# A change to a kernel

A Trainium2 kernel in raw Bass. Each change is traced through the code before it is run; then its result is given, and at the end why.

## The inputs

From the reference program:

~~~python
kernel_name = 'mk_adaln_ffn_d2_seqx_r4_6dad5e'
~~~

The reference program's inputs, by name, type and shape:

~~~text
x: float32 [8, 256, 1024]
itok_B_0_7: int32 [8]
itok_B_0_23: int32 [8]
L0_cond_W: float32 [1024, 1024]
L0_cond_Wr: float32 [8, 1024]
L0_cond_A: float32 [8, 16, 1024]
L0_cond_B: float32 [8, 1024, 16]
L0_ffn_route_w: float32 [8, 1024]
L0_ffn_A: float32 [8, 16, 1024]
L0_ffn_Bw: float32 [8, 1024, 16]
L1_cond_W: float32 [1024, 1024]
L1_cond_b: float32 [1024]
L1_cond_lora_As: float32 [32, 1024, 16]
L1_cond_lora_Bs: float32 [32, 16, 1024]
L1_ffn_W_base: float32 [1024, 1024]
L1_ffn_b_base: float32 [1024]
L1_ffn_W_router: float32 [8, 1024]
L1_ffn_A: float32 [8, 16, 1024]
L1_ffn_B: float32 [8, 1024, 16]
~~~

## The kernel

This version passes the check below. Parts that the changes do not touch are left out, as marked.

~~~python
from contextlib import ExitStack
import concourse.bass as bass
from concourse import mybir
P = 128
F32 = mybir.dt.float32
F32R = mybir.dt.float32r
U32 = mybir.dt.uint32
I32 = mybir.dt.int32
ALU = mybir.AluOpType
ACT = mybir.ActivationFunctionType
def adaln_ffn(nc, x, lang_ids, slot_ids, W0, Wr0, A0c, B0, route_w, A0f, Bw, W1, b1, lora_As, lora_Bs,
              Wb, b_base, W_router, A1, B1, out):
    NB, SEQ, D = x.shape
    T = NB * SEQ
    NT = T // P
    TPB = SEQ // P
    K = D // P
    E, R, _ = A0c.shape
    ER = E * R
    RC = E + ER
    C0C = ER + E + RC
    MC = RC + D
    MW = MC + R
    ZC = R + RC
    HALF = D // 2
    PART = MW // 3
    Y_OF = [(0, PART - ZC), (PART - ZC, PART), (2 * PART - ZC, PART)]
    LANG_BIAS = 5.0
    GROUPS = [(0, 3), (3, 3), (6, 2)]
# ... lines 30 to 32 left out
    fe_hi_dram = nc.dram_tensor("fe_hi_dram", (P + 1, MC), F32, kind="Internal").ap()
    fe_lo_dram = nc.dram_tensor("fe_lo_dram", (P + 1, MC), F32, kind="Internal").ap()
    b1_dram = nc.dram_tensor("b1_dram", (P, D), F32, kind="Internal").ap()
    x1_dram = nc.dram_tensor("x1_dram", (P, D), F32, kind="Internal").ap()
    ctx = ExitStack()
    with ctx:
        def sb(name, shape, dt=F32, where=None):
            return (where or ctx).enter_context(nc.sbuf_tensor(name, shape, dt))
        def sem(name):
            return ctx.enter_context(nc.semaphore(name))
# ... lines 43 to 50 left out
        ws_hi = [sb(f"ws_hi{i}", [P, D], F32R) for i in range(2)]
        ws_lo = [sb(f"ws_lo{i}", [P, D], F32R) for i in range(2)]
# ... lines 53 to 55 left out
        ids = sb("ids", [1, 2 * NB], I32)
# ... lines 57 to 63 left out
        hg, wh, wz = sb("hg", [P, ER]), sb("wh", [P, ER]), sb("wz", [P, ER])
# ... lines 65 to 67 left out
        def gate_tiles(n):
            return dict(lg=sb(f"lg{n}", [P, E]), mx=sb(f"mx{n}", [P, 8]), ix=sb(f"ix{n}", [P, 8], U32),
                        ixf=sb(f"ixf{n}", [P, 2]), ex=sb(f"ex{n}", [P, 1]), den=sb(f"den{n}", [P, 1]),
                        w=sb(f"w{n}", [P, 2]), ga=sb(f"ga{n}", [P, E]), gb=sb(f"gb{n}", [P, E]),
                        g=sb(f"g{n}", [P, E]))
        G0, G1, GT = gate_tiles("c"), gate_tiles("f"), gate_tiles("t")
        with ExitStack() as first:
            wraw = [sb(f"wraw{i}", [P, D], where=first) for i in (0, 1)] + wraw_late
            R0T = sb("R0T", [P, K, 2 * RC], F32R, first)
            R0Thi, R0Tlo = R0T[:, :, 0:RC], R0T[:, :, RC:2 * RC]
            a0f, a0c = sb("a0f", [P, D], where=first), sb("a0c", [P, D], where=first)
            routers = sb("routers", [E, 2, D], where=first)
            b0raw, bwraw = sb("b0raw", [P, D], where=first), sb("bwraw", [P, D], where=first)
            bw_j, b1_j = sb("bw_j", [P, D], where=first), sb("b1_j", [P, D], where=first)
            b0hi, b0lo = sb("b0hi", [P, D], F32R, first), sb("b0lo", [P, D], F32R, first)
            xin_first, x1_first = sb("xin_first", [P, D], where=first), sb("x1_first", [P, D], where=first)
            xT_first = [sb("xThi_first", [P, D], F32R, first), sb("xTlo_first", [P, D], F32R, first)]
        with ExitStack() as before_m:
            sb("below_b_acc", [P, (K - 1) * MW + R], where=before_m)
            b_acc = sb("b_acc", [P, MC], where=before_m)
        Mhi = sb("Mhi", [P, K, MW], F32R)
        Mlo = sb("Mlo", [P, K, MW], F32R)
        with ExitStack() as second:
            WbThi, WbTlo = sb("WbThi", [P, K, MC], F32R, second), sb("WbTlo", [P, K, MC], F32R, second)
        B1Thi, B1Tlo = ws_hi[0], ws_lo[0]
# ... lines 93 to 98 left out
        banks = ctx.enter_context(nc.psum_tensor("banks", [P, 8, 512], F32))
        pm = [banks[:, i, :] for i in range(3)]
        p0, pt = banks[:, 3, :], banks[:, 4, :]
        big = [banks[:, 5 + i, :] for i in range(3)]
        pt_h1, pt_hg, pt_wz, pt_wh = (pt[:, P * i:P * (i + 1)] for i in range(4))
# ... lines 104 to 107 left out
        ids_in, lang_in, brow_in, bbase_in = sem("ids_in"), sem("lang_in"), sem("brow_in"), sem("bbase_in")
        a0f_in, a0c_in, r0_in = sem("a0f_in"), sem("a0c_in"), sem("r0_in")
        b0_in, bw_in, b1_in = sem("b0_in"), sem("bw_in"), sem("b1_in")
        bw_j_ready, b1_j_ready, b1_stored = sem("bw_j_ready"), sem("b1_j_ready"), sem("b1_stored")
        x1_stored = sem("x1_stored")
        wr0_in, a1_in, r1_in, bs_in = (sem(n) for n in ("wr0_in", "a1_in", "r1_in", "bs_in"))
        x0_in = sem("x0_in")
        wraw_in = [sem(f"wraw_in{i}") for i in range(4)]
        unit_done, unit_hi, unit_lo = sem("unit_done"), sem("unit_hi"), sem("unit_lo")
# ... lines 117 to 120 left out
        fe_done, fe_hi, fe_lo, fe_stored = sem("fe_done"), sem("fe_hi"), sem("fe_lo"), sem("fe_stored")
        bcol_turned, bcol_ready, acc_step = sem("bcol_turned"), sem("bcol_ready"), sem("acc_step")
        bias_done, brow_hi, brow_lo = sem("bias_done"), sem("brow_hi"), sem("brow_lo")
        w1_hi, w1_lo = sem("w1_hi"), sem("w1_lo")
        m_done, m_hi, m_lo = sem("m_done"), sem("m_hi"), sem("m_lo")
# ... lines 126 to 134 left out
        hg_ready, thg_done, hgT_hi, hgT_lo = sem("hg_ready"), sem("thg_done"), sem("hgT_hi"), sem("hgT_lo")
        z0_done, wh_ready, twh_done = sem("z0_done"), sem("wh_ready"), sem("twh_done")
        whT_hi, whT_lo = sem("whT_hi"), sem("whT_lo")
        xl_done, x1_ready, tx1_done = sem("xl_done"), sem("x1_ready"), sem("tx1_done")
# ... lines 139 to 145 left out
        def rows(t, k):
            return t[:, k * P:(k + 1) * P]
        def turn_rc(a, router, thi, tlo, c0, split, waits, router_first):
            units = []
            for k0, n in GROUPS:
                moves = []
                for j in range(n):
                    ao, ro = (j * RC + E, j * RC) if router_first else (j * RC, j * RC + ER)
                    moves += [(ao, ER, split(a, k0 + j)), (ro, E, split(router, k0 + j))]
                dst = [t[:, k0:k0 + n, c0:c0 + RC] for t in (thi, tlo)]
                units.append((moves, dst, (n * RC, "p (k c) -> p k c", dict(k=n)), 1.0, waits))
            return units
        def strided(t, j):
            return t[:, j::K]
        def by_j(t):
            return t[:, :].rearrange("p (e j r) -> p j e r", e=E, j=K)
        def j_first(t):
            return t[:, :].rearrange("p (j e r) -> p j e r", e=E, j=K)
        def turn_b(src, thi, tlo, scale, waits):
            return [([(i * P, P, rows(src, j0 + i)) for i in range(4)],
                     [t[:, :].rearrange("p (o j) -> p o j", j=K)[:, :, j0:j0 + 4] for t in (thi, tlo)],
                     (512, "p (j o) -> p o j", dict(j=4)), scale, waits) for j0 in (0, 4)]
        units_r0 = turn_rc(a0f, routers[:, 1, :], R0Thi, R0Tlo, 0, strided, [(a0f_in, 16), (r0_in, 16)], True)
        units_a0 = turn_rc(a0c, routers[:, 0, :], C0hi, C0lo, 0, rows, [(a0c_in, 16), (wr0_in, 16)], False)
        units_bw = turn_b(bw_j, BwThi, BwTlo, 1.0, [(bw_j_ready, 1)])
        units_b1 = turn_b(wraw[2], B1Thi, B1Tlo, 2.0, [(wraw_in[2], 16 * 9)])
        units_wb = []
        for o in range(K):
            for k0 in (0, 4):
# ... lines 175 to 178 left out
        units_r1 = turn_rc(a0c, routers[:, 0, :], WbThi, WbTlo, 0, rows, [(a1_in, 16), (r1_in, 16)], True)
        units_bs = [([(i * P, P, rows(bwraw, k0 + i)) for i in range(4)],
                     [t[:, k0 * P:(k0 + 4) * P] for t in (ws_hi[1], ws_lo[1])],
                     (512, None, {}), 1.0, [(bs_in, 16 * NB)]) for k0 in (0, 4)]
        units_first = units_r0 + units_a0 + units_bw
        units_second = units_wb + units_r1 + units_bs
        NU1 = len(units_first)
        NU2 = NU1 + len(units_second)
        def unit_bank(q):
            return big[q % 3] if q < NU2 else (p0, pt)[q - NU2]
        def psum_of(q, unit):
            width, how, dims = unit[2]
            v = unit_bank(q)[:, 0:width]
            return v.rearrange(how, **dims) if how else v
        def split_of(hi, lo, k):
            return rows(hi, k), rows(lo, k)
        CHUNKS = [(0, 388), (388, 388), (776, MC - 776)]
        M_BANKS = [pm, big]
        c0_sums = [t[:, 0:4 * RC].rearrange("p (k c) -> p k c", k=4) for t in (a0f, x1_first)]
        XT_BANKS, XL_BANKS = big[1:3], big[0:2]
        XT_FIRST, XL_FIRST = pm[0:2], [pm[2], p0]
        X1T_BANKS = [big[2], big[0]]
        X1T_FIRST, XT_SECOND = [p0, pt], pm[1:3]
        def wait_earlier(eng, s, n):
            if not isinstance(n, int) or n > 0:
                eng.wait_ge(s, n)
        @block.sync
        def _(sp):
# ... lines 207 to 209 left out
            def load_b(raw, src, s):
                sp.dma_start(raw[:, :].rearrange("p (e c) -> p e c", e=E),
                             src.rearrange("e (p j) r -> p e (j r)", j=K)).then_inc(s, 16)
            for j in range(K):
                if j >= 4:
                    sp.wait_ge(w0_hi, j - 3)
                    sp.wait_ge(w0_lo, j - 3)
                sp.dma_start(wraw[j % 4][:, :], w0v[:, j, :]).then_inc(wraw_in[j % 4], 16)
                if j == 3:
                    sp.dma_start(routers[:, 0, :], Wr0).then_inc(wr0_in, 16)
                if j == 5:
                    load_b(b0raw, B0, b0_in)
            sp.dma_start(xin_first[:, :], xf[0:P, :]).then_inc(x0_in, 16)
            sp.dma_start(a0c[:, :], A0c.rearrange("e r d -> (e r) d")).then_inc(a0c_in, 16)
            load_b(bwraw, Bw, bw_in)
            sp.dma_start(brow[:, :], b1.rearrange("(k p) -> k p", k=K)).then_inc(brow_in, 16)
            for o in range(K):
                if o < 4:
                    sp.wait_ge(w0_hi, o + 5)
                    sp.wait_ge(w0_lo, o + 5)
                else:
                    sp.wait_ge(unit_done, NU1 + 2 * (o - 4) + 2)
                sp.dma_start(wraw[o % 4][:, :], Wb[o * P:(o + 1) * P, :]).then_inc(wraw_in[o % 4], 16)
                if o == 3:
                    sp.wait_ge(b0_lo, 1)
                    load_b(b0raw, B1, b1_in)
                    sp.wait_ge(unit_done, 6)
                    sp.dma_start(a0c[:, :], A1.rearrange("e r d -> (e r) d")).then_inc(a1_in, 16)
                    sp.dma_start(routers[:, 0, :], W_router).then_inc(r1_in, 16)
            sp.wait_ge(ids_in, 32)
            sp.wait_ge(bw_j_ready, 1)
            for b in range(NB):
                slot = sp.value_load(ids[0:1, NB + b:NB + b + 1], min_val=0, max_val=lora_Bs.shape[0] - 1)
                sp.dma_start(bwraw[b * R:(b + 1) * R, :],
                             lora_Bs[bass.ds(slot, 1), :, :].rearrange("s r d -> (s r) d")).then_inc(bs_in, 16)
            w1v = W1.rearrange("(m p) i -> p m i", p=P)
            for par in range(2):
                sp.wait_ge(unit_done, NU1 + 2 * (6 + par) + 2)
                sp.dma_start(wraw[2 + par][:, :].rearrange("p (m c) -> p m c", m=K),
                             w1v[:, :, par * P:(par + 1) * P]).then_inc(wraw_in[2 + par], 16)
            sp.wait_ge(b1_j_ready, 1)
            sp.dma_start(b1_dram, b1_j[:, :]).then_inc(b1_stored, 16)
            sp.wait_ge(x1_ready, 2)
            sp.dma_start(x1_dram, x1_first[:, :]).then_inc(x1_stored, 16)
            sp.wait_ge(fe_hi, 3)
            sp.wait_ge(fe_lo, 3)
            sp.dma_start(fe_hi_dram[0:P, :], Mhi[:, K - 1, R:MW].bitcast(F32)).then_inc(fe_stored, 16)
            sp.dma_start(fe_lo_dram[0:P, :], Mlo[:, K - 1, R:MW].bitcast(F32)).then_inc(fe_stored, 16)
            sp.wait_ge(acc_step, 1)
            sp.dma_start(b_acc[0:1, RC:MC], b_base.rearrange("(a o) -> a o", a=1)).then_inc(bbase_in, 16)
            with sp.Fori(0, K // 2 - 1) as i:
                for par in range(2):
                    sp.wait_ge(w1_hi, i * 2 + par + 1)
                    sp.wait_ge(w1_lo, i * 2 + par + 1)
                    sp.dma_start(wraw[2 + par][:, :].rearrange("p (m c) -> p m c", m=K),
                                 w1v[:, :, bass.ds((i * 2 + 2 + par) * P, P)]).then_inc(wraw_in[2 + par], 16)
            blocks = [(0, fe_hi_dram), (32, fe_lo_dram), (64, fe_hi_dram)]
            def load_e(b):
                for p, src in blocks:
                    sp.dma_start(Ebuf[p:p + R, :].bitcast(F32), src[bass.ds(b * R, R), 0:RC]).then_inc(e_in, 16)
            def load_f(b):
                for p, src in blocks:
                    sp.dma_start(Fbuf[p:p + R, :].bitcast(F32), src[bass.ds(b * R, R), RC:MC]).then_inc(f_in, 16)
            def load_as(b, guard):
                slot = sp.value_load(ids[0:1, bass.ds(NB + b, 1)], min_val=0, max_val=lora_As.shape[0] - 1)
                src = lora_As[bass.ds(slot, 1), :, :].rearrange("s (k p) r -> p (s k) r", p=P)
                if guard:
                    sp.wait_ge(as_hi, b)
                    sp.wait_ge(as_lo, b)
                sp.dma_start(asraw[:, :, :], src).then_inc(as_in, 16)
            def load_x(t, turn):
                sp.dma_start(xin[turn][:, :], xf[bass.ds(t * P, P), :]).then_inc(x_in[turn], 16)
            sp.wait_ge(w1_hi, K - 1)
            sp.wait_ge(w1_lo, K - 1)
            sp.wait_ge(b1_stored, 16)
            sp.dma_start(wraw[2][:, :], b1_dram).then_inc(wraw_in[2], 16)
            sp.wait_ge(w1_hi, K)
            sp.wait_ge(w1_lo, K)
            sp.wait_ge(x1_stored, 16)
            sp.dma_start(wraw[3][:, :], x1_dram).then_inc(wraw_in[3], 16)
            load_as(0, False)
# ... lines 291 to 326 left out
            for par in range(2):
                slot_dmas(NT - 2 + par, par, NB - 1, True, False)
            sp.wait_ge(y_out, 16 * (NT - 1 + len(Y_OF)))
        @block.gpsimd
        def _(gp):
            gp.memset(ident[:, :], 0.0).then_inc(gp_step, 1)
            gp.wait_ge(gp_step, 1)
            gp.affine_select(out=ident[:, :], in_=ident[:, :], compare_op=ALU.not_equal, fill=1.0,
                             base=0, pattern=[[-1, P]], channel_multiplier=1).then_inc(ident_ready, 1)
            gp.dma_start(ids[0:1, 0:NB], lang_ids.rearrange("(a b) -> a b", a=1)).then_inc(ids_in, 16)
            gp.dma_start(ids[0:1, NB:2 * NB], slot_ids.rearrange("(a b) -> a b", a=1)).then_inc(ids_in, 16)
            gp.dma_start(lang[:, :], lang_ids.rearrange("(a b) -> a b", a=1).broadcast_to([P, NB])).then_inc(lang_in, 16)
            gp.iota(iota[:, :], pattern=[[1, E]], base=0, channel_multiplier=0,
                    allow_small_or_imprecise_dtypes=True).then_inc(gp_step, 1)
            gp.memset(ones[:, :], 1.0).then_inc(gp_step, 1)
            gp.wait_ge(bw_in, 16)
            gp.tensor_copy(j_first(bw_j), by_j(bwraw)).then_inc(bw_j_ready, 1)
            gp.wait_ge(b1_in, 16)
            gp.tensor_copy(j_first(b1_j), by_j(b0raw)).then_inc(b1_j_ready, 1)
            gp.wait_ge(m_done, 3 * K)
            gp.memset(Fbuf[:, :].bitcast(F32), 0.0).then_inc(memsets_done, 1)
        @block.scalar
        def _(act):
            def copy_units(q0, units):
                for q, unit in enumerate(units, q0):
                    act.wait_ge(unit_done, q + 1)
                    act.activation(unit[1][0], psum_of(q, unit), ACT.Copy, scale=unit[3]).then_inc(unit_hi, 1)
            def hi_half(done, nth, dst, src, ready):
                act.wait_ge(done, nth)
                act.activation(dst, src, ACT.Copy).then_inc(ready, 1)
            copy_units(0, units_r0[0:1])
            for j in range(K):
                act.wait_ge(wraw_in[j % 4], 16 * (j // 4 + 1))
                if j >= 2:
                    act.wait_ge(w0_used, j - 1)
                act.activation(ws_hi[j % 2][:, :], wraw[j % 4][:, :], ACT.Copy).then_inc(w0_hi, 1)
                if j == 0:
                    copy_units(1, units_r0[1:3])
                if j == 6:
                    act.wait_ge(b0_in, 16)
                    act.activation(j_first(b0hi), by_j(b0raw), ACT.Copy).then_inc(b0_hi, 1)
            act.wait_ge(w0_used, K)
            for g in range(2):
# ... lines 370 to 378 left out
            def xT_part(t, xT, at=XT_BANKS):
                wait_earlier(act, p0_done, t)
                for h in range(2):
                    hi_half(tx_done, t * 2 + h + 1, xT[0][:, h * HALF:(h + 1) * HALF], at[h][:, :], xT_hi)
            def exp0(t):
                act.wait_ge(max0_ready, t + 1)
                act.activation(G0["ex"][:, :], G0["mx"][:, 0:1], ACT.Exp, bias=G0["mx"][:, 1:2], scale=-1.0)\
                   .then_inc(exp0_ready, 1)
            def exp1(t):
                act.wait_ge(max1_ready, t + 1)
                act.activation(G1["ex"][:, :], G1["mx"][:, 0:1], ACT.Exp, bias=G1["mx"][:, 1:2], scale=-1.0)\
                   .then_inc(exp1_ready, 1)
            def hgT_part(t):
                wait_earlier(act, z0_done, t)
                hi_half(thg_done, t + 1, hgThi[:, :], pt_hg, hgT_hi)
            def whT_part(t):
                wait_earlier(act, xl_done, t * 2)
                hi_half(twh_done, t + 1, whThi[:, :], pt_wh, whT_hi)
            def x1T_part(t, turn, at=X1T_BANKS):
                wait_earlier(act, main_done, t * 3 - 3)
                for h in range(2):
                    hi_half(tx1_done, t * 2 + h + 1, x1T[turn][0][:, h * HALF:(h + 1) * HALF],
                            at[h], x1T_hi)
            def hsT_part(t):
                wait_earlier(act, main_done, t * 3)
                hi_half(ths_done, t + 1, hsT[:, :], pt_h1[0:96, :], hsT_ready)
            def wzT_part(t):
                wait_earlier(act, main_done, t * 3)
                hi_half(twz_done, t + 1, wzThi[:, :], pt_wz, wzT_hi)
            def as_part(b):
                act.wait_ge(as_in, b * 16 + 16)
                wait_earlier(act, h1_done, b * 2)
                act.activation(Mhi[:, :, 0:R], asraw[:, :, :], ACT.Copy).then_inc(as_hi, 1)
            def wb_tiles(o0, o1):
                copy_units(NU1 + 2 * o0, units_wb[2 * o0:2 * o1])
            wb_tiles(0, 1)
            exp0(0)
            wb_tiles(1, 3)
            hgT_part(0)
            wb_tiles(3, 6)
            whT_part(0)
            wb_tiles(6, K)
            copy_units(NU1 + 2 * K, units_r1 + units_bs)
            act.wait_ge(wraw_in[2], 80)
            act.activation(ws_hi[0][:, :], wraw[2][:, :], ACT.Copy).then_inc(w1_hi, 1)
            act.wait_ge(x1_stored, 16)
            for c, (c0, n) in enumerate(CHUNKS):
                act.wait_ge(fe_done, c + 1)
                act.activation(Mhi[:, K - 1, R + c0:R + c0 + n], pm[c][:, 0:n], ACT.Copy, scale=2.0).then_inc(fe_hi, 1)
            act.wait_ge(wraw_in[3], 80)
            act.activation(ws_hi[1][:, :], wraw[3][:, :], ACT.Copy).then_inc(w1_hi, 1)
            act.wait_ge(fe_stored, 32)
            def keep_m(i, par, chunks=range(3)):
                for c in chunks:
                    c0, n = CHUNKS[c]
                    act.wait_ge(m_done, i * 6 + par * 3 + c + 1)
                    act.activation(Mhi[:, bass.ds(i * 2 + par, 1), R + c0:R + c0 + n],
                                   M_BANKS[par][c][:, 0:n].unsqueeze(1), ACT.Copy).then_inc(m_hi, 1)
            with act.Fori(0, K // 2 - 1) as i:
                for par in range(2):
                    keep_m(i, par)
                    act.wait_ge(wraw_in[2 + par], i * 16 + 16 * 6)
                    act.activation(ws_hi[par][:, :], wraw[2 + par][:, :], ACT.Copy).then_inc(w1_hi, 1)
            keep_m(K // 2 - 1, 0)
            copy_units(NU2, units_b1)
            as_part(0)
            for c, (c0, n) in enumerate(CHUNKS):
                act.wait_ge(bias_done, c + 1)
                act.activation(Mhi[0:1, K - 1, R + c0:R + c0 + n], pm[c][0:1, 0:n], ACT.Copy).then_inc(brow_hi, 1)
            act.wait_ge(fe_stored, 64)
            keep_m(K // 2 - 1, 1, (0, 1))
# ... lines 450 to 452 left out
            keep_m(K // 2 - 1, 1, (2,))
            def slot(m, par, b, has_a, has_n):
                if has_a:
                    exp0(m + 1)
# ... lines 457 to 476 left out
        def _(dve):
            def lo(out_, src, hi, scale=1.0):
                return dve.scalar_tensor_tensor(out=out_, in0=src, scalar=scale, in1=hi.bitcast(F32),
                                                op0=ALU.mult, op1=ALU.subtract)
            def lo_units(q0, units):
                for q, unit in enumerate(units, q0):
                    dve.wait_ge(unit_hi, q + 1)
                    lo(unit[1][1], psum_of(q, unit), unit[1][0], unit[3]).then_inc(unit_lo, 1)
# ... lines 485 to 523 left out
            def xT_part(t, xT, at=XT_BANKS):
                for h in range(2):
                    dve.wait_ge(xT_hi, t * 2 + h + 1)
                    s = slice(h * HALF, (h + 1) * HALF)
                    lo(xT[1][:, s], at[h][:, :], xT[0][:, s]).then_inc(xT_lo, 1)
            G_STEPS = 8
            def iota_there():
                dve.wait_ge(gp_step, 2)
            def spread(out_, h, g):
                return dve.tensor_tensor(out_.rearrange("p (e r) -> p e r", e=E), h.rearrange("p (e r) -> p e r", e=E),
                                         g[:, :].unsqueeze(2).broadcast_to([P, E, R]), ALU.mult)
            def gates0(t, b):
                dve.wait_ge(p0_done, t + 1)
                dve.tensor_tensor(G0["lg"][:, :], p0[:, ER:ER + E], bias[:, bass.ds(b * E, E)], ALU.add).then_inc(lg0_ready, 1)
                iota_there()
                dve.wait_ge(lg0_ready, t + 1)
                gates_from(G0, G0["lg"][:, :], t, g0_step, max0_ready, exp0_ready)
                wait_earlier(dve, thg_done, t)
                spread(hg[:, :], p0[:, 0:ER], G0["g"]).then_inc(hg_ready, 1)
            def gates_from(G, logits, t, step, max_ready, exp_ready, meanwhile=None):
                def at(n):
                    dve.wait_ge(step, t * G_STEPS + n)
# ... lines 546 to 567 left out
            def gates1(t, meanwhile):
                dve.wait_ge(z1_done, t + 1)
                dve.tensor_copy(G1["lg"][:, :], pm[0][:, R:R + E]).then_inc(lg1_ready, 1)
                iota_there()
                dve.wait_ge(lg1_ready, t + 1)
                gates_from(G1, G1["lg"][:, :], t, g1_step, max1_ready, exp1_ready, meanwhile)
                wait_earlier(dve, twz_done, t)
                spread(wz[:, :], pm[0][:, R + E:ZC], G1["g"]).then_inc(wz_ready, 1)
            def top1(t):
                TOP = 3
                def at(n):
                    dve.wait_ge(top_step, t * TOP + n)
                z = ER + E
                dve.wait_ge(z0_done, t + 1)
                dve.tensor_copy(GT["lg"][:, :], p0[:, z:z + E]).then_inc(lgt_ready, 1)
                iota_there()
                dve.wait_ge(lgt_ready, t + 1)
                dve.max(GT["mx"][:, :], GT["lg"][:, :]).then_inc(maxt_ready, 1)
                iota_there()
                dve.wait_ge(maxt_ready, t + 1)
                dve.max_index(GT["ix"][:, :], GT["mx"][:, :], GT["lg"][:, :]).then_inc(top_step, 1)
                at(1)
                dve.tensor_copy(GT["ixf"][:, :], GT["ix"][:, 0:2]).then_inc(top_step, 1)
                at(2)
                dve.tensor_scalar(GT["g"][:, :], iota[:, :], GT["ixf"][:, 0:1], GT["mx"][:, 0:1],
                                  ALU.is_equal, ALU.mult).then_inc(top_step, 1)
                at(3)
                wait_earlier(dve, twh_done, t)
                spread(wh[:, :], p0[:, z + E:C0C], GT["g"]).then_inc(wh_ready, 1)
            def hgT_part(t):
                dve.wait_ge(hgT_hi, t + 1)
                lo(hgTlo[:, :], pt_hg, hgThi[:, :]).then_inc(hgT_lo, 1)
            def whT_part(t):
                dve.wait_ge(whT_hi, t + 1)
                lo(whTlo[:, :], pt_wh, whThi[:, :]).then_inc(whT_lo, 1)
            def wzT_part(t):
                dve.wait_ge(wzT_hi, t + 1)
                lo(wzTlo[:, :], pt_wz, wzThi[:, :]).then_inc(wzT_lo, 1)
            def x1_part(t, dst, src, at=XL_BANKS):
                wait_earlier(dve, tx1_done, t * 2 - 2)
                for h in range(2):
                    dve.wait_ge(xl_done, t * 2 + h + 1)
                    s = slice(h * HALF, (h + 1) * HALF)
                    dve.tensor_tensor(dst[:, s], at[h][:, :], src[:, s], ALU.add).then_inc(x1_ready, 1)
            def x1T_part(t, turn, at=X1T_BANKS):
                for h in range(2):
                    dve.wait_ge(x1T_hi, t * 2 + h + 1)
                    s = slice(h * HALF, (h + 1) * HALF)
                    lo(x1T[turn][1][:, s], at[h][:, :], x1T[turn][0][:, s]).then_inc(x1T_lo, 1)
            def hs_part(t):
                dve.wait_ge(h1_done, t + 1)
                wait_earlier(dve, ths_done, t)
                dve.tensor_copy(hs[:, 0:64].rearrange("p (b c) -> p b c", b=2)[:, :, 0:R],
                                pm[0][:, 0:R].unsqueeze(1).broadcast_to([P, 2, R])).then_inc(hs_hi, 1)
                dve.wait_ge(hs_hi, t + 1)
                lo(hs[:, 64:64 + R], pm[0][:, 0:R], hs[:, 0:R]).then_inc(hs_ready, 1)
            def y_part(t, x1_rows, c):
                y0, n = Y_OF[c]
                dve.wait_ge(main_done, t * 3 + c + 1)
                if c == 0:
                    wait_earlier(dve, y_out, t * 16)
                dve.tensor_tensor(ybuf[:, y0:y0 + n], pm[c][:, PART - n:PART], x1_rows[:, y0:y0 + n], ALU.add)\
                   .then_inc(y_ready, 1)
            def as_part(b):
                dve.wait_ge(as_hi, b + 1)
                lo(Mlo[:, :, 0:R], asraw[:, :, :], Mhi[:, :, 0:R]).then_inc(as_lo, 1)
            def wb_tiles(o0, o1):
                lo_units(NU1 + 2 * o0, units_wb[2 * o0:2 * o1])
            dve.wait_ge(bias_step, 3 + NB)
            dve.wait_ge(bcol_turned, 1)
            dve.tensor_copy(bcol[:, :], pt[:, 0:K]).then_inc(bcol_ready, 1)
            wb_tiles(0, 1)
            gates0(0, 0)
            wb_tiles(1, 3)
            hgT_part(0)
            wb_tiles(3, 4)
            top1(0)
            wb_tiles(4, 6)
            whT_part(0)
            wb_tiles(6, 7)
            x1_part(0, x1_first, xin_first, XL_FIRST)
            wb_tiles(7, K)
            lo_units(NU1 + 2 * K, units_r1 + units_bs)
            dve.wait_ge(w1_hi, 1)
            lo(ws_lo[0][:, :], wraw[2][:, :], ws_hi[0][:, :]).then_inc(w1_lo, 1)
            for c, (c0, n) in enumerate(CHUNKS):
                dve.wait_ge(fe_hi, c + 1)
                lo(Mlo[:, K - 1, R + c0:R + c0 + n], pm[c][:, 0:n], Mhi[:, K - 1, R + c0:R + c0 + n], 2.0)\
                    .then_inc(fe_lo, 1)
            dve.wait_ge(w1_hi, 2)
            lo(ws_lo[1][:, :], wraw[3][:, :], ws_hi[1][:, :]).then_inc(w1_lo, 1)
            dve.wait_ge(fe_stored, 32)
            dve.memset(b_acc[:, :], 0.0).then_inc(acc_step, 1)
            dve.wait_ge(bcol_ready, 1)
            dve.wait_ge(bbase_in, 16)
            def b_times(k, nth):
                for n, t in enumerate((WbThi, WbTlo)):
                    dve.wait_ge(acc_step, nth * 2 + n + 1)
                    dve.scalar_tensor_tensor(out=b_acc[:, :].unsqueeze(1), in0=t[:, bass.ds(k, 1), :].bitcast(F32),
                                             scalar=bcol[:, bass.ds(k, 1)], in1=b_acc[:, :].unsqueeze(1),
                                             op0=ALU.mult, op1=ALU.add).then_inc(acc_step, 1)
            b_times(K - 2, 0)
            b_times(K - 1, 1)
            def keep_m(i, par, chunks=range(3)):
                for c in chunks:
                    c0, n = CHUNKS[c]
                    dve.wait_ge(m_hi, i * 6 + par * 3 + c + 1)
                    lo(Mlo[:, bass.ds(i * 2 + par, 1), R + c0:R + c0 + n], M_BANKS[par][c][:, 0:n].unsqueeze(1),
                       Mhi[:, bass.ds(i * 2 + par, 1), R + c0:R + c0 + n]).then_inc(m_lo, 1)
            with dve.Fori(0, K // 2 - 1) as i:
                for par in range(2):
# ... lines 679 to 723 left out
        def _(pe):
            def turn_units(q0, units):
                for q, unit in enumerate(units, q0):
                    for s, v in unit[4]:
                        pe.wait_ge(s, v)
                    if q >= 3:
                        pe.wait_ge(unit_lo, q - 2)
                    for col, width, src in unit[0]:
                        kp = src.shape[0]
                        ins = pe.transpose(unit_bank(q)[:, col:col + width], src, ident[0:kp, 0:kp])
                    ins.then_inc(unit_done, 1)
            def three(out_, l, r, start, stop, **kw):
                pe.matmul(out_, l[0], r[0], start=start, stop=False, **kw)
                pe.matmul(out_, l[0], r[1], start=False, stop=False, **kw)
                return pe.matmul(out_, l[1], r[0], start=False, stop=stop, **kw)
# ... lines 739 to 750 left out
            def turn_x(src, at):
                for h in range(2):
                    for k in range(4):
                        ins = pe.transpose(rows(at[h], k), rows(src, 4 * h + k), ident[:, :])
                    ins.then_inc(tx_done, 1)
# ... lines 756 to 767 left out
            def small0(t, xT):
                pe.wait_ge(xT_lo, t * 2 + 2)
                for k in range(K):
                    ins = three(p0[:, 0:C0C], split_of(xT[0], xT[1], k), (C0hi[:, k, :], C0lo[:, k, :]),
                                k == 0, k == K - 1, skip_group_check=True)
                ins.then_inc(p0_done, 1)
            def turn_small(s, nth, dst, src, done):
                pe.wait_ge(s, nth)
                pe.transpose(dst, src, ident[:, :]).then_inc(done, 1)
            def add_lora0(t):
                pe.wait_ge(hgT_lo, t + 1)
                three(p0[:, ER + E:C0C], (hgThi[:, :], hgTlo[:, :]), (D0hi[:, :], D0lo[:, :]), False, True,
                      skip_group_check=True).then_inc(z0_done, 1)
            def ffn0(t, guard, at=XL_BANKS):
                pe.wait_ge(whT_lo, t + 1)
                for h in range(2):
                    if guard:
                        if h == 0:
                            pe.wait_ge(x1T_lo, t * 2)
                        else:
                            pe.wait_ge(xT_lo, t * 2 + 1)
                    s = slice(h * HALF, (h + 1) * HALF)
                    three(at[h][:, :], (whThi[:, :], whTlo[:, :]), (BwThi[:, s], BwTlo[:, s]), True, True)\
                        .then_inc(xl_done, 1)
            def turn_x1(t, src):
                for h in range(2):
                    if h == 0:
                        pe.wait_ge(xT_lo, t * 2 + 2)
                        pe.wait_ge(x1_ready, t * 2 + 1)
                    else:
                        pe.wait_ge(x1_ready, t * 2 + 2)
                    for k in range(4):
                        ins = pe.transpose(rows(big[2 - 2 * h], k), rows(src, 4 * h + k), ident[:, :])
                    ins.then_inc(tx1_done, 1)
            def turn_x_main(t, turn, nth):
                pe.wait_ge(x_in[turn], nth * 16)
                for h in range(2):
                    if h == 0:
                        pe.wait_ge(x1_ready, t * 2)
                    else:
                        pe.wait_ge(x1T_lo, t * 2 - 1)
                    for k in range(4):
                        ins = pe.transpose(rows(big[1 + h], k), rows(xin[turn], 4 * h + k), ident[:, :])
                    ins.then_inc(tx_done, 1)
            def wb_tiles(o0, o1):
                turn_units(NU1 + 2 * o0, units_wb[2 * o0:2 * o1])
            wb_tiles(0, 1)
            pe.wait_ge(c0_lo, 2)
            pe.wait_ge(d0w_lo, 1)
            small0(0, xT_first)
            wb_tiles(1, 3)
            turn_small(hg_ready, 1, pt_hg, hg[:, :], thg_done)
            wb_tiles(3, 4)
            add_lora0(0)
            wb_tiles(4, 6)
            turn_small(wh_ready, 1, pt_wh, wh[:, :], twh_done)
            wb_tiles(6, 7)
            ffn0(0, False, XL_FIRST)
            wb_tiles(7, K)
            turn_units(NU1 + 2 * K, units_r1 + units_bs)
            pe.wait_ge(unit_lo, NU2)
            pe.wait_ge(x1_ready, 2)
            for c, (c0, n) in enumerate(CHUNKS):
                for k in range(K):
                    ins = three(pm[c][:, 0:n], split_of(ws_hi[1], ws_lo[1], k),
                                (WbThi[:, k, c0:c0 + n], WbTlo[:, k, c0:c0 + n]), k == 0, k == K - 1)
                ins.then_inc(fe_done, 1)
            def m_chunk(i, par, c):
                c0, n = CHUNKS[c]
                for k in range(K):
                    ins = three(M_BANKS[par][c][:, 0:n], split_of(ws_hi[par], ws_lo[par], k),
                                (WbThi[:, k, c0:c0 + n], WbTlo[:, k, c0:c0 + n]), k == 0, k == K - 1)
                ins.then_inc(m_done, 1)
            for par in range(2):
                pe.wait_ge(w1_lo, par + 1)
                for c in range(3):
                    if par == 0:
                        pe.wait_ge(fe_lo, c + 1)
                    m_chunk(0, par, c)
            with pe.Fori(1, K // 2 - 1) as i:
                for par in range(2):
                    pe.wait_ge(w1_lo, i * 2 + par + 1)
                    for c in range(3):
                        pe.wait_ge(m_lo, i * 6 + par * 3 + c - 5)
                        m_chunk(i, par, c)
            pe.wait_ge(w1_lo, K - 1)
            for c in range(3):
                pe.wait_ge(m_lo, 3 * (K - 3) + c + 1 - 3)
                m_chunk(K // 2 - 1, 0, c)
            turn_units(NU2, units_b1)
            pe.wait_ge(w1_lo, K)
            pe.wait_ge(m_lo, 3 * (K - 2))
            m_chunk(K // 2 - 1, 1, 0)
# ... lines 861 to 863 left out
            for c, (c0, n) in enumerate(CHUNKS):
                pe.matmul(pm[c][:, 0:n], ones[:, :], b_acc[:, c0:c0 + n], start=True, stop=True).then_inc(bias_done, 1)
            m_chunk(K // 2 - 1, 1, 1)
            pe.wait_ge(wraw_in[3], 16 * 9)
            pe.wait_ge(unit_lo, NU2 + 2)
            for h in range(2):
                for k in range(4):
                    ins = pe.transpose(rows(X1T_FIRST[h], k), rows(wraw[3], 4 * h + k), ident[:, :])
                ins.then_inc(tx1_done, 1)
            m_chunk(K // 2 - 1, 1, 2)
            pe.wait_ge(x_in[1], 16)
# ... lines 875 to 877 left out
            pe.wait_ge(bias_step, 3)
            def slot(m, par, b, has_a, has_n, first=False):
                a, n = m + 1, m + 2
                xa = x1T[par]
                late = 3 if first else 0
                def main(s0, s1):
                    for step in range(s0, s1):
                        c, k = step // K, step % K
                        s = slice(c * PART, (c + 1) * PART)
                        if first and step == K // 2:
                            pe.wait_ge(x1T_lo, 2)
                        if first and step == 2 * K:
                            pe.wait_ge(m_lo, 3 * K)
                        ins = three(pm[c][:, 0:PART], split_of(xa[0], xa[1], k), (Mhi[:, k, s], Mlo[:, k, s]),
                                    k == 0, c == 0 and k == K - 1, skip_group_check=True)
                        if step == K - 1:
                            ins.then_inc(h1_done, 1)
                def lora(c):
                    y0, n = Y_OF[c]
                    y, s = pm[c][:, PART - n:PART], slice(y0, y0 + n)
                    three(y, (wzThi[:, :], wzTlo[:, :]), (B1Thi[:, s], B1Tlo[:, s]), False, False,
                          skip_group_check=True)
                    pe.matmul(y, hsT[:, :], Fbuf[:, s], start=False, stop=True, skip_group_check=True)\
                      .then_inc(main_done, 1)
# ... lines 902 to 948 left out
            def turn_small_hs(m):
                pe.wait_ge(hs_ready, m + 1)
                pe.transpose(pt_h1[0:96, :], hs[:, :].bitcast(F32), ident[:, :]).then_inc(ths_done, 1)
# ... lines 952 to 958 left out
_INS = ['x', 'itok_B_0_7', 'itok_B_0_23', 'L0_cond_W', 'L0_cond_Wr', 'L0_cond_A', 'L0_cond_B', 'L0_ffn_route_w',
        'L0_ffn_A', 'L0_ffn_Bw', 'L1_cond_W', 'L1_cond_b', 'L1_cond_lora_As', 'L1_cond_lora_Bs', 'L1_ffn_W_base',
        'L1_ffn_b_base', 'L1_ffn_W_router', 'L1_ffn_A', 'L1_ffn_B']
def kernel(**inputs):
# ... lines 963 to 968 left out
    for name in _INS:
        a = _np.ascontiguousarray(inputs[name])
        arrays[f"in_{name}_dram"] = a
        args.append(nc.dram_tensor(f"in_{name}_dram", a.shape, _mybir.dt.from_np(a.dtype), kind="ExternalInput").ap())
    out = nc.dram_tensor("out_dram", inputs["x"].shape, F32, kind="ExternalOutput").ap()
# ... lines 974 to 977 left out
~~~

## The check

Each version is built for the chip and then run in the instruction-level simulator with its race detector on. The run must end, and the outputs must be finite and agree with the reference within bounds. A version can fail by a data race, a semaphore race, a deadlock, NaN or inf, wrong values, a read of memory that it has not written, or a refusal by the build. The simulator fills memory that was never written with NaN and refuses most reads of bytes that still belong to an earlier tile. The race detector takes semaphore waits and drains, with what follows from them, as order. Queue order serves between TensorE's matmuls and transposes, except in the row-tile case below; on another engine it does not order a compute instruction's write after an earlier compute instruction's read, whatever the distance. It also counts as data races, when nothing orders them, two engines on one PSUM bank and 32-partition quadrant, reads included; two matmuls from different row tiles of one tiling mode into one bank and quadrant; and two Pool instructions in which different Q7 cores both read or both write the same 16 partitions, the cores being counted from each operand's start partition. A wait on an engine's compute instruction covers its earlier compute instructions. Most reads of SBUF or PSUM bytes last written under another tensor's name are refused, padding included.

## Change 1, to the kernel above

~~~diff
--- before.py
+++ after.py
@@ -75,12 +75,12 @@
             wraw = [sb(f"wraw{i}", [P, D], where=first) for i in (0, 1)] + wraw_late
             R0T = sb("R0T", [P, K, 2 * RC], F32R, first)
             R0Thi, R0Tlo = R0T[:, :, 0:RC], R0T[:, :, RC:2 * RC]
+            xin_first, x1_first = sb("xin_first", [P, D], where=first), sb("x1_first", [P, D], where=first)
             a0f, a0c = sb("a0f", [P, D], where=first), sb("a0c", [P, D], where=first)
             routers = sb("routers", [E, 2, D], where=first)
             b0raw, bwraw = sb("b0raw", [P, D], where=first), sb("bwraw", [P, D], where=first)
             bw_j, b1_j = sb("bw_j", [P, D], where=first), sb("b1_j", [P, D], where=first)
             b0hi, b0lo = sb("b0hi", [P, D], F32R, first), sb("b0lo", [P, D], F32R, first)
-            xin_first, x1_first = sb("xin_first", [P, D], where=first), sb("x1_first", [P, D], where=first)
             xT_first = [sb("xThi_first", [P, D], F32R, first), sb("xTlo_first", [P, D], F32R, first)]
         with ExitStack() as before_m:
             sb("below_b_acc", [P, (K - 1) * MW + R], where=before_m)
@@ -168,7 +168,7 @@
         units_r0 = turn_rc(a0f, routers[:, 1, :], R0Thi, R0Tlo, 0, strided, [(a0f_in, 16), (r0_in, 16)], True)
         units_a0 = turn_rc(a0c, routers[:, 0, :], C0hi, C0lo, 0, rows, [(a0c_in, 16), (wr0_in, 16)], False)
         units_bw = turn_b(bw_j, BwThi, BwTlo, 1.0, [(bw_j_ready, 1)])
-        units_b1 = turn_b(wraw[2], B1Thi, B1Tlo, 2.0, [(wraw_in[2], 16 * 9)])
+        units_b1 = turn_b(wraw[2], B1Thi, B1Tlo, 2.0, [(wraw_in[2], 16 * 8)])
         units_wb = []
         for o in range(K):
             for k0 in (0, 4):
@@ -181,9 +181,13 @@
                      [t[:, k0 * P:(k0 + 4) * P] for t in (ws_hi[1], ws_lo[1])],
                      (512, None, {}), 1.0, [(bs_in, 16 * NB)]) for k0 in (0, 4)]
         units_first = units_r0 + units_a0 + units_bw
-        units_second = units_wb + units_r1 + units_bs
+        WB0 = 2
+        units_second = units_wb[:2 * WB0] + units_r1 + units_bs + units_wb[2 * WB0:]
         NU1 = len(units_first)
         NU2 = NU1 + len(units_second)
+        NEF = NU1 + 2 * WB0 + len(units_r1) + len(units_bs)
+        def wb_turned(o):
+            return (NU1 if o < WB0 else NEF - 2 * WB0) + 2 * o + 2
         def unit_bank(q):
             return big[q % 3] if q < NU2 else (p0, pt)[q - NU2]
         def psum_of(q, unit):
@@ -196,7 +200,7 @@
         M_BANKS = [pm, big]
         c0_sums = [t[:, 0:4 * RC].rearrange("p (k c) -> p k c", k=4) for t in (a0f, x1_first)]
         XT_BANKS, XL_BANKS = big[1:3], big[0:2]
-        XT_FIRST, XL_FIRST = pm[0:2], [pm[2], p0]
+        XT_FIRST, XL_FIRST = pm[0:2], [p0, pt]
         X1T_BANKS = [big[2], big[0]]
         X1T_FIRST, XT_SECOND = [p0, pt], pm[1:3]
         def wait_earlier(eng, s, n):
@@ -228,7 +232,7 @@
                     sp.wait_ge(w0_hi, o + 5)
                     sp.wait_ge(w0_lo, o + 5)
                 else:
-                    sp.wait_ge(unit_done, NU1 + 2 * (o - 4) + 2)
+                    sp.wait_ge(unit_done, wb_turned(o - 4))
                 sp.dma_start(wraw[o % 4][:, :], Wb[o * P:(o + 1) * P, :]).then_inc(wraw_in[o % 4], 16)
                 if o == 3:
                     sp.wait_ge(b0_lo, 1)
@@ -237,16 +241,13 @@
                     sp.dma_start(a0c[:, :], A1.rearrange("e r d -> (e r) d")).then_inc(a1_in, 16)
                     sp.dma_start(routers[:, 0, :], W_router).then_inc(r1_in, 16)
             sp.wait_ge(ids_in, 32)
-            sp.wait_ge(bw_j_ready, 1)
-            for b in range(NB):
-                slot = sp.value_load(ids[0:1, NB + b:NB + b + 1], min_val=0, max_val=lora_Bs.shape[0] - 1)
-                sp.dma_start(bwraw[b * R:(b + 1) * R, :],
-                             lora_Bs[bass.ds(slot, 1), :, :].rearrange("s r d -> (s r) d")).then_inc(bs_in, 16)
             w1v = W1.rearrange("(m p) i -> p m i", p=P)
-            for par in range(2):
-                sp.wait_ge(unit_done, NU1 + 2 * (6 + par) + 2)
-                sp.dma_start(wraw[2 + par][:, :].rearrange("p (m c) -> p m c", m=K),
-                             w1v[:, :, par * P:(par + 1) * P]).then_inc(wraw_in[2 + par], 16)
+            def load_w1(tile, buffer):
+                sp.dma_start(wraw[buffer][:, :].rearrange("p (m c) -> p m c", m=K),
+                             w1v[:, :, bass.ds(tile * P, P)]).then_inc(wraw_in[buffer], 16)
+            for n in range(4):
+                sp.wait_ge(unit_done, wb_turned(4 + n))
+                load_w1(n, n)
             sp.wait_ge(b1_j_ready, 1)
             sp.dma_start(b1_dram, b1_j[:, :]).then_inc(b1_stored, 16)
             sp.wait_ge(x1_ready, 2)
@@ -257,12 +258,11 @@
             sp.dma_start(fe_lo_dram[0:P, :], Mlo[:, K - 1, R:MW].bitcast(F32)).then_inc(fe_stored, 16)
             sp.wait_ge(acc_step, 1)
             sp.dma_start(b_acc[0:1, RC:MC], b_base.rearrange("(a o) -> a o", a=1)).then_inc(bbase_in, 16)
-            with sp.Fori(0, K // 2 - 1) as i:
+            with sp.Fori(2, K // 2) as i:
                 for par in range(2):
-                    sp.wait_ge(w1_hi, i * 2 + par + 1)
-                    sp.wait_ge(w1_lo, i * 2 + par + 1)
-                    sp.dma_start(wraw[2 + par][:, :].rearrange("p (m c) -> p m c", m=K),
-                                 w1v[:, :, bass.ds((i * 2 + 2 + par) * P, P)]).then_inc(wraw_in[2 + par], 16)
+                    sp.wait_ge(w1_hi, i * 2 + par - 1)
+                    sp.wait_ge(w1_lo, i * 2 + par - 1)
+                    load_w1(i * 2 + par, 2 + par)
             blocks = [(0, fe_hi_dram), (32, fe_lo_dram), (64, fe_hi_dram)]
             def load_e(b):
                 for p, src in blocks:
@@ -341,6 +341,12 @@
             gp.memset(ones[:, :], 1.0).then_inc(gp_step, 1)
             gp.wait_ge(bw_in, 16)
             gp.tensor_copy(j_first(bw_j), by_j(bwraw)).then_inc(bw_j_ready, 1)
+            gp.wait_ge(ids_in, 32)
+            gp.wait_ge(bw_j_ready, 1)
+            for b in range(NB):
+                slot = gp.value_load(ids[0:1, NB + b:NB + b + 1], min_val=0, max_val=lora_Bs.shape[0] - 1)
+                gp.dma_start(bwraw[b * R:(b + 1) * R, :],
+                             lora_Bs[bass.ds(slot, 1), :, :].rearrange("s r d -> (s r) d")).then_inc(bs_in, 16)
             gp.wait_ge(b1_in, 16)
             gp.tensor_copy(j_first(b1_j), by_j(b0raw)).then_inc(b1_j_ready, 1)
             gp.wait_ge(m_done, 3 * K)
@@ -409,24 +415,27 @@
                 act.wait_ge(as_in, b * 16 + 16)
                 wait_earlier(act, h1_done, b * 2)
                 act.activation(Mhi[:, :, 0:R], asraw[:, :, :], ACT.Copy).then_inc(as_hi, 1)
-            def wb_tiles(o0, o1):
-                copy_units(NU1 + 2 * o0, units_wb[2 * o0:2 * o1])
-            wb_tiles(0, 1)
-            exp0(0)
-            wb_tiles(1, 3)
-            hgT_part(0)
-            wb_tiles(3, 6)
-            whT_part(0)
-            wb_tiles(6, K)
-            copy_units(NU1 + 2 * K, units_r1 + units_bs)
-            act.wait_ge(wraw_in[2], 80)
-            act.activation(ws_hi[0][:, :], wraw[2][:, :], ACT.Copy).then_inc(w1_hi, 1)
-            act.wait_ge(x1_stored, 16)
-            for c, (c0, n) in enumerate(CHUNKS):
+            def keep_fe(c):
+                c0, n = CHUNKS[c]
                 act.wait_ge(fe_done, c + 1)
                 act.activation(Mhi[:, K - 1, R + c0:R + c0 + n], pm[c][:, 0:n], ACT.Copy, scale=2.0).then_inc(fe_hi, 1)
-            act.wait_ge(wraw_in[3], 80)
-            act.activation(ws_hi[1][:, :], wraw[3][:, :], ACT.Copy).then_inc(w1_hi, 1)
+            copy_units(NU1, units_second[:NEF - NU1])
+            exp0(0)
+            copy_units(NEF, units_second[NEF - NU1:NEF - NU1 + 4])
+            hgT_part(0)
+            copy_units(NEF + 4, units_second[NEF - NU1 + 4:NEF - NU1 + 8])
+            keep_fe(0)
+            copy_units(NEF + 8, units_second[NEF - NU1 + 8:])
+            whT_part(0)
+            act.wait_ge(wraw_in[0], 80)
+            act.activation(ws_hi[0][:, :], wraw[0][:, :], ACT.Copy).then_inc(w1_hi, 1)
+            keep_fe(1)
+            keep_fe(2)
+            act.wait_ge(wraw_in[1], 80)
+            act.activation(ws_hi[1][:, :], wraw[1][:, :], ACT.Copy).then_inc(w1_hi, 1)
+            act.wait_ge(w1_lo, 2)
+            act.wait_ge(b1_stored, 16)
+            act.wait_ge(x1_stored, 16)
             act.wait_ge(fe_stored, 32)
             def keep_m(i, par, chunks=range(3)):
                 for c in chunks:
@@ -437,7 +446,7 @@
             with act.Fori(0, K // 2 - 1) as i:
                 for par in range(2):
                     keep_m(i, par)
-                    act.wait_ge(wraw_in[2 + par], i * 16 + 16 * 6)
+                    act.wait_ge(wraw_in[2 + par], i * 16 + 16 * 5)
                     act.activation(ws_hi[par][:, :], wraw[2 + par][:, :], ACT.Copy).then_inc(w1_hi, 1)
             keep_m(K // 2 - 1, 0)
             copy_units(NU2, units_b1)
@@ -631,31 +640,30 @@
             def as_part(b):
                 dve.wait_ge(as_hi, b + 1)
                 lo(Mlo[:, :, 0:R], asraw[:, :, :], Mhi[:, :, 0:R]).then_inc(as_lo, 1)
-            def wb_tiles(o0, o1):
-                lo_units(NU1 + 2 * o0, units_wb[2 * o0:2 * o1])
+            def keep_fe(c):
+                c0, n = CHUNKS[c]
+                dve.wait_ge(fe_hi, c + 1)
+                lo(Mlo[:, K - 1, R + c0:R + c0 + n], pm[c][:, 0:n], Mhi[:, K - 1, R + c0:R + c0 + n], 2.0)\
+                    .then_inc(fe_lo, 1)
             dve.wait_ge(bias_step, 3 + NB)
             dve.wait_ge(bcol_turned, 1)
             dve.tensor_copy(bcol[:, :], pt[:, 0:K]).then_inc(bcol_ready, 1)
-            wb_tiles(0, 1)
+            lo_units(NU1, units_second[:NEF - NU1])
             gates0(0, 0)
-            wb_tiles(1, 3)
+            lo_units(NEF, units_second[NEF - NU1:NEF - NU1 + 4])
             hgT_part(0)
-            wb_tiles(3, 4)
+            lo_units(NEF + 4, units_second[NEF - NU1 + 4:NEF - NU1 + 8])
+            keep_fe(0)
             top1(0)
-            wb_tiles(4, 6)
+            lo_units(NEF + 8, units_second[NEF - NU1 + 8:])
             whT_part(0)
-            wb_tiles(6, 7)
+            dve.wait_ge(w1_hi, 1)
+            lo(ws_lo[0][:, :], wraw[0][:, :], ws_hi[0][:, :]).then_inc(w1_lo, 1)
+            keep_fe(1)
             x1_part(0, x1_first, xin_first, XL_FIRST)
-            wb_tiles(7, K)
-            lo_units(NU1 + 2 * K, units_r1 + units_bs)
-            dve.wait_ge(w1_hi, 1)
-            lo(ws_lo[0][:, :], wraw[2][:, :], ws_hi[0][:, :]).then_inc(w1_lo, 1)
-            for c, (c0, n) in enumerate(CHUNKS):
-                dve.wait_ge(fe_hi, c + 1)
-                lo(Mlo[:, K - 1, R + c0:R + c0 + n], pm[c][:, 0:n], Mhi[:, K - 1, R + c0:R + c0 + n], 2.0)\
-                    .then_inc(fe_lo, 1)
+            keep_fe(2)
             dve.wait_ge(w1_hi, 2)
-            lo(ws_lo[1][:, :], wraw[3][:, :], ws_hi[1][:, :]).then_inc(w1_lo, 1)
+            lo(ws_lo[1][:, :], wraw[1][:, :], ws_hi[1][:, :]).then_inc(w1_lo, 1)
             dve.wait_ge(fe_stored, 32)
             dve.memset(b_acc[:, :], 0.0).then_inc(acc_step, 1)
             dve.wait_ge(bcol_ready, 1)
@@ -809,29 +817,32 @@
                     for k in range(4):
                         ins = pe.transpose(rows(big[1 + h], k), rows(xin[turn], 4 * h + k), ident[:, :])
                     ins.then_inc(tx_done, 1)
-            def wb_tiles(o0, o1):
-                turn_units(NU1 + 2 * o0, units_wb[2 * o0:2 * o1])
-            wb_tiles(0, 1)
+            def fe_steps(s0, s1):
+                for step in range(s0, s1):
+                    c, k = step // K, step % K
+                    c0, n = CHUNKS[c]
+                    ins = three(pm[c][:, 0:n], split_of(ws_hi[1], ws_lo[1], k),
+                                (WbThi[:, k, c0:c0 + n], WbTlo[:, k, c0:c0 + n]), k == 0, k == K - 1)
+                    if k == K - 1:
+                        ins.then_inc(fe_done, 1)
+            turn_units(NU1, units_second[:NEF - NU1])
             pe.wait_ge(c0_lo, 2)
             pe.wait_ge(d0w_lo, 1)
             small0(0, xT_first)
-            wb_tiles(1, 3)
-            turn_small(hg_ready, 1, pt_hg, hg[:, :], thg_done)
-            wb_tiles(3, 4)
-            add_lora0(0)
-            wb_tiles(4, 6)
+            pe.wait_ge(unit_lo, NEF)
+            for n, unit in enumerate(units_second[NEF - NU1:]):
+                if n == 4:
+                    turn_small(hg_ready, 1, pt_hg, hg[:, :], thg_done)
+                if n == 8:
+                    pe.wait_ge(unit_lo, wb_turned(4))
+                    add_lora0(0)
+                turn_units(NEF + n, [unit])
+                fe_steps(n, n + 1)
             turn_small(wh_ready, 1, pt_wh, wh[:, :], twh_done)
-            wb_tiles(6, 7)
+            fe_steps(12, 2 * K)
             ffn0(0, False, XL_FIRST)
-            wb_tiles(7, K)
-            turn_units(NU1 + 2 * K, units_r1 + units_bs)
             pe.wait_ge(unit_lo, NU2)
-            pe.wait_ge(x1_ready, 2)
-            for c, (c0, n) in enumerate(CHUNKS):
-                for k in range(K):
-                    ins = three(pm[c][:, 0:n], split_of(ws_hi[1], ws_lo[1], k),
-                                (WbThi[:, k, c0:c0 + n], WbTlo[:, k, c0:c0 + n]), k == 0, k == K - 1)
-                ins.then_inc(fe_done, 1)
+            fe_steps(2 * K, 3 * K)
             def m_chunk(i, par, c):
                 c0, n = CHUNKS[c]
                 for k in range(K):
@@ -864,7 +875,7 @@
             for c, (c0, n) in enumerate(CHUNKS):
                 pe.matmul(pm[c][:, 0:n], ones[:, :], b_acc[:, c0:c0 + n], start=True, stop=True).then_inc(bias_done, 1)
             m_chunk(K // 2 - 1, 1, 1)
-            pe.wait_ge(wraw_in[3], 16 * 9)
+            pe.wait_ge(wraw_in[3], 16 * 8)
             pe.wait_ge(unit_lo, NU2 + 2)
             for h in range(2):
                 for k in range(4):
~~~

### Trace

1. The diff, in order.
- `xin_first, x1_first` move ahead of `a0f`, so SBUF addresses shift.
- `units_b1` waits for 16*8 on `wraw_in[2]`.
- `units_second` becomes four Wb units, r1, bs, then the other Wb units; `NEF` and `wb_turned` are new.
- `XL_FIRST` becomes `[p0, pt]`, banks 3 and 4.
- SP: Wb guards use `wb_turned`; W1 tiles 0..3 go to wraw[0..3]; the loop runs over 2..3; the lora_Bs loads leave.
- Pool: it takes those loads, on `bs_in`.
- ACT and DVE: `keep_fe` is interleaved, tiles 0 and 1 come from wraw[0] and wraw[1], and ACT gains waits on `w1_lo` and `b1_stored`, while its wait on `x1_stored` moves.
- PE: `fe_steps` is interleaved, and the `x1_ready` wait goes.
- `wraw_in[3]` is waited at 16*8.

2. Sizes. The views imply K=8, ER=128, E=8, R=16, NB=8, so RC=136, MC=1160, MW=1176. NU1=3+3+2=8, NU2=8+16+3+2=29, NEF=8+4+3+2=17. Units: q8..11 are Wb o=0,1; q12..14 r1; q15,16 bs; q17..28 Wb o=2..7. `wb_turned` gives 10, 12, 19, 21, 23, 25, 27, 29, each the count after that tile's second unit.

3. Moved addresses, in bytes per partition from the base of `first`. wraw0,1 occupy 0..8192, R0T ..16896, xin_first ..20992, x1_first ..25088, a0f ..29184, a0c ..33280, routers ..41472, b0raw ..45568, bwraw ..49664, bw_j ..53760, b1_j ..57856, b0hi/b0lo ..66048, xT_first ..74240. Mhi is 0..37632 and Mlo 37632..75264, so WbT starts beyond `first`. The total is unchanged, since only the order moved.

4. Does the early `keep_fe` hit live data? Mhi row 7 past R is 32992..37632: the tail of a0c, then routers. Their last readers are the r1 transposes q12..14, and PE issues them before fe step 7, whose `fe_done` ACT awaits. Mlo row 7 past R is 70624..75264, over xTlo_first, read by `small0(0)`, also earlier on PE. b0raw, which Pool may still read, no longer lies under Mhi row 7. No live bytes are touched.

5. Do the M rows hit live data? Mhi row 0 (64..4704) covers wraw[0] and the start of wraw[1]. DVE reads both for `ws_lo`; the new `act.wait_ge(w1_lo, 2)` precedes `keep_m`. Rows 3..5 cover xin_first and x1_first; `x1_stored` 16 follows both `x1_part` halves and the DMA's read. Mlo rows 3,4 cover b1_j, and rows 0,1 b0raw: `b1_stored` 16 follows Pool's copy and the store, and DVE reaches `keep_m` through `m_hi`. Each overlap has its wait.

6. wraw counts. Each buffer gets two W0 loads, then two Wb loads: 64. W1 tiles 0..3 bring 80; ACT waits for 80 on [0] and [1]. In `act.Fori` the waits are i*16+80: 80, 96, 112 for tiles 2/3, 4/5, 6/7. b1 and x1 come next at 128=16*8, matching both changed constants. SP's loop at i=2 waits `w1_hi`/`w1_lo` 3 and 4, exactly tiles 2 and 3 consumed; at i=3 it waits 5 and 6. Tile 6 is count 7, and `sp.wait_ge(w1_hi, K - 1)` guards b1. W1 tile 0 overwrites Wb 4 after unit_done 23; tile 3 overwrites Wb 7 after 29. Counts agree.

7. Is WbT written before `fe_steps` reads it? The destination lines of `units_wb` are left out; the fe split presumes that tile o fills columns 136+128o onward. Chunk 0 reads 0..388: r1 and o=0,1 up to 392; `pe.wait_ge(unit_lo, NEF)` covers those and bs in ws_hi/ws_lo[1]. Chunk 1 reads 388..776, ending exactly at o=4's end, 136+640; `unit_lo` 23 is waited at n=8. Chunk 2 needs o=5..7 and follows `unit_lo` 29. Steps are 0..11 in the loop, then 12..15, then 16..23: all 24, once each.

8. Does the interleaving deadlock? q17 needs unit_lo 15, and q19 needs 17. q20 needs 18: DVE's q17 comes after gates0, which needs small0 and exp0, both already reachable. At n=4 PE waits `hg_ready` from gates0; ACT copies q17..20, then hgT. q24 needs unit_lo 22, which DVE gives after hgT_part. ACT's `keep_fe(0)` needs step 7, which follows q24. At n=8 unit_lo 23 comes before DVE's keep_fe. `add_lora0` frees top1. q28 needs unit_lo 26, which is after top1. Then wh, its transpose, ACT and DVE whT after q28, and ffn0. `keep_fe(1)` needs step 15, before ffn0. The last chunk needs unit_lo 29, already given before whT_part. ACT's x1 and b1 waits precede no SP prerequisite: SP needs only W1 loads, Pool's copy and x1_ready by then. No cycle appears.

9. PSUM. Could pm[0] still be in use at step 0? `small0` waited `xT_lo` 2, after ACT's and DVE's reads of XT_FIRST. ffn0 overwrites p0 and pt after whT_lo 1, which follows top1's p0 reads, ACT's pt read and the earlier hg reads. x1_part h=0 reads p0 while PE writes pt, another bank. With the x1_ready wait gone, who orders the b1 units into p0/pt after x1_part? `m_chunk(0,0,2)` waits `fe_lo` 3, issued after x1_part on DVE; a wait covers earlier instructions. The open group in pm[0] shares no bank with the transposes, so its has_written bits are not cleared (the Trainium skill, PSUM — Partial Sum Buffer: clearing is per bank and quadrant).

10. Other reuse. ACT overwrites ws_hi[1] after keep_fe(2), hence after fe_done 3; DVE follows at w1_hi 2. ws_hi[0] is not read by fe, and w0_used 8 was awaited. M chunk 0 in bank 0 waits fe_lo 1. M in big banks follows unit_lo 29.

11. Pool's loads. It waits ids_in 32 and bw_j_ready 1 before overwriting bwraw, which its copy read. Eight DMAs raise bs_in to 128, and only the full 128 is awaited, as the Trainium skill's DMA: Bandwidth & Descriptors requires. The rows are 8*16=128, fully written, with no cast. B1's copy waits behind issue only; SP's B1 load depends on b0_lo and W0, not on Pool. A plain dynamic DRAM row is legal from that queue.

12. Weighing: no fault follows from the printed lines. The riskiest access is ACT's `keep_m` into the bytes of wraw[0], wraw[1] and x1_first, closed by waits on `w1_lo` 2 and `x1_stored` 16. Next is fe chunk 1 against Wb tile 4, closed by unit_lo 23. The residue is the hidden Wb destinations and hidden early bank users. The forecast is a pass.

Verdict before the run: it passes the check (chance of passing: 86 in 100).

### Result

The version passed the check.

## Why change 1 passed

A near version failed with a data race:

~~~text
RaceCondition: Single-core race (core 0)
WRITE(Mhi) without proper synchronization with prior op READ(wraw1) which is DVE instruction #92, but this WRITE is only synchronized with DVE instructions through #91.
Prior Instruction I-1065 : DVE TensorScalarPtr wait:S[w1_hi]>=2 out=[dt.float32r@ws_lo1_set:[[1024, 128], [1, 1024]]] in=[dt.float32@wraw1_set:[[1024, 128], [1, 1024]], 1, dt.float32@ws_hi1_set:[[1024, 128], [1, 1024]]] op0=AluOpType.mult reverse0=False op1=AluOpType.subtract reverse1=False apply_transpose=False is_tensor_scalar_addr=False is_scalar_tensor_tensor=True is_tensor_tensor_scan=False negate_second_output=False  update:S[w1_lo]++1
[cut]
~~~

From that version to this one:

~~~diff
--- before.py
+++ after.py
@@ -434,4 +434,5 @@
             act.wait_ge(wraw_in[1], 80)
             act.activation(ws_hi[1][:, :], wraw[1][:, :], ACT.Copy).then_inc(w1_hi, 1)
+            act.wait_ge(w1_lo, 2)
             act.wait_ge(b1_stored, 16)
             act.wait_ge(x1_stored, 16)
~~~

The easiest place to break is the reuse of `wraw[0]` and `wraw[1]`. W1 tiles 0 and 1 now land there through `load_w1(n, n)`, and both buffers lie in `first`, under `Mhi`. From the base of `first`, `wraw1` is bytes 4096..8192. `keep_m(0, 0)` writes row 0 of `Mhi`, and its chunk 2 covers 3168..4704, so it reaches `wraw1`.

DVE reads `wraw[1]` in the `lo` that makes `ws_lo[1]` and raises `w1_lo` to 2. Without the added wait, `keep_m(0, 0)` rests on `m_done`. The PE chunks behind that waited only for `w1_lo` 1 and `fe_lo` up to 3, and `fe_stored` 32 also reaches no further than `fe_lo` 3. The DVE instruction giving `fe_lo` 3 stands just before that `lo`.

The near version's message says this: prior READ(wraw1) is DVE #92 (I-1065), the write is ordered only through #91. The writer is not named; likely it is ACT's chunk 2 of `keep_m(0, 0)`. `act.wait_ge(w1_lo, 2)` orders it after #92.

In the kernel before the change, tiles 0 and 1 used `wraw[2]` and `wraw[3]`, from `wraw_late`, outside `first`. The deciding rule, from the message and the check: a write over bytes under another name needs semaphore order after the last read on another engine.

On a chip. No chip run of this version is shown, and a pass in the simulator leaves that open.

The trace in hindsight. The forecast was right. Step 5 decided it: it placed `Mhi` row 0 over `wraw[0]` and the start of `wraw[1]` and named `act.wait_ge(w1_lo, 2)`, the very line the near version lacks. Recounted: `NEF` 17, `NU2` 29, `wb_turned(4)` 23, `wraw_in[2]` 128 before the b1 units, `Mhi` row 7 past R at 32992..37632.

Step 7 rested on the left-out destinations of `units_wb`, and step 12 kept hidden bank users open. The pass settles for the simulator that chunk 1 finds its Wb columns written and that no hidden bank user collides.

To carry over. When staging moves into a buffer whose bytes a later tensor reuses, find the last reader on each engine and check that waits or drains order the first overwrite after it: for a compute reader, a wait for its own increment or that of a later compute instruction on that engine serves, for a DMA a wait for its own full count; a chain ending one instruction earlier on that engine is not enough.
